# A change to a kernel

A Trainium2 kernel in raw Bass. Each change is traced through the code before it is run; then its result is given, and at the end why.

## The inputs

The reference program's inputs, by name, type and shape:

~~~text
x: float32 [8192, 128]
adj: int32 [8192, 8192]
L0_gnn_W: float32 [128, 128]
L0_gnn_a: float32 [256, 1]
L1_gnn_W: float32 [128, 128]
L1_gnn_a: float32 [64, 1]
L1_gnn_gamma: float32 [128]
L1_gnn_beta: float32 [128]
L2_gnn_W: float32 [128, 128]
L2_gnn_b: float32 [128]
L3_gnn_W_w: float32 [128, 128]
L3_gnn_W_b: float32 [128]
L3_gnn_a: float32 [256, 1]
~~~

## The kernel

This version passes the check below. Parts that the changes do not touch are left out, as marked.

~~~python
import concourse.bass as bass
from concourse import mybir
from contextlib import ExitStack
from math import exp
F32 = mybir.dt.float32
F16 = mybir.dt.float16
F8 = mybir.dt.float8e5
I32 = mybir.dt.int32
U8 = mybir.dt.uint8
U16 = mybir.dt.uint16
ALU = mybir.AluOpType
ACT = mybir.ActivationFunctionType
AX = mybir.AxisListType
RMAX = bass.bass_isa.ReduceOp.max
P = 128
BW = 2048
BANK = 512
SLOTS = 4
QR = 4
CAP = 80.0
EPS = 1e-5
CODE_SCALE = 40.0
CODE_BIAS = 0.4054651 - CODE_SCALE
BIT_GT0 = 5
BIT_EQ1 = 1
BIT_2_M7 = 13
MR = 2
PLACES = {
    "attention": {"project_1": 0, "project_2": 3, "project_3": 6, "residual_1": 4, "residual_2": 7,
                  "residual_3": 10, "mean_rows_a": 12, "mean_rows_b": 14, "means_0": 16, "deviations_0a": 17,
                  "deviations_0b": 19, "scales_0": 22, "normalize_0a": 23, "normalize_0b": 25, "store": 27,
                  "finish_0": 28, "split": 30},
    "mask": {"project_1": 0, "project_2": 2, "project_3": 4, "residual_1": 4, "residual_2": 6,
             "residual_3": 8, "mean_rows_a": 9, "mean_rows_b": 9, "means_0": 10, "deviations_0a": 11,
             "deviations_0b": 11, "scales_0": 13, "normalize_0a": 14, "normalize_0b": 14, "own_norm": 16,
             "means_1": 17, "deviations_1a": 17, "deviations_1b": 17, "scales_1": 20, "normalize_1a": 21,
             "normalize_1b": 21, "put": 15, "s2": 16, "turn": 14, "turned": 17, "s1_rows": 18, "s1_stored": 19,
             "finish_0": 17, "finish_1": 23, "split": 23},
    "tail": {"put": 0, "turn": 0, "turned": 4, "s1_rows": 4, "s1_stored": 8, "finish_0": 6},
    "mean_0": {"mean": 17, "mean_copied": 22},
# ... lines 41 to 43 left out
PLACES_OF_TURN = {"attention": QR * SLOTS, "mask": QR * SLOTS // 2}
GT = 3
EB = 3
PROJECTIONS = 3
SPLIT = 4096.0
def graph_layers(nc, x, x_t, adj, w0, w0_t, a0, w1, gamma, beta, w2_t, b2, w3, w3_t, a3, b3, out):
    N, D = x.shape
    NT = N // P
    NB = N // BW
    BT = BW // P
    NQ = NT // SLOTS
    TURNS = NQ // QR
    BK = BW // BANK
    NG = -(-BT // GT)
    with ExitStack() as ctx:
        def sb(name, shape, dt):
            return ctx.enter_context(nc.sbuf_tensor(name, shape, dt))
        def sem(name):
            return ctx.enter_context(nc.semaphore(name))
        code_dram = nc.dram_tensor("code_dram", [NB * NT, P, BW], U8, kind="Internal").ap()
        code_quads = code_dram.rearrange("(n s) p w -> n p s w", s=SLOTS)
        x_in = sb("x_in", [P, NT, D], F32)
# ... lines 66 to 70 left out
        prob = sb("prob", [P, SLOTS, BW], F32)
# ... lines 72 to 83 left out
        sq3 = sq[:, :].rearrange("p (t d) -> p t d", d=D)
        x_t_sb = [prob[:, 3, :], res[:, :, :].rearrange("p t d -> p (t d)"), sq[:, :], sums_t[:, :]]
# ... lines 86 to 88 left out
        ones = sb("ones", [P, P], F32)
        s2_row = sb("s2_row", [P, D], F32)
        eps_c = sb("eps_c", [P, 1], F32)
        minus_1 = sb("minus_1", [P, 1], F32)
# ... lines 93 to 96 left out
        w_tr = [prob[:, 2, n * D:(n + 1) * D] for n in range(2)]
        gamma_b = sb("gamma_b", [P, D], F32)
        beta_b = sb("beta_b", [P, D], F32)
        a_cols = sb("a_cols", [P, 4], F32)
        b3_col = sb("b3_col", [P, 1], F32)
        b2_row = sb("b2_row", [1, D], F32)
        b3_wide = prob[:, 2, 2 * D:3 * D]
        a2_wide = prob[:, 2, 3 * D:4 * D]
        b3_b = sb("b3_b", [P, D], F32)
        sv0 = sb("sv0", [P, 2], F32)
        c3 = sb("c3", [P, 1], F32)
        s_nat = sb("s_nat", [P, NT, 2], F32)
        x_part = sb("x_part", [P, NB, D], F32)
        mean_b = sb("mean_b", [P, D], F32)
# ... lines 111 to 114 left out
        v_nat = sb("v_nat", [P, NT], F32)
        v_mean = sb("v_mean", [P, NT], F32)
        den = sb("den", [P, 4, BT], F32)
        s2_rel = den[:, :, :].rearrange("p a t -> p (a t)")
        stat = sb("stat", [P, 5, BT], F32)
        acc = ctx.enter_context(nc.psum_tensor("acc", [P, BK, BANK], F32))
        epi = [ctx.enter_context(nc.psum_tensor(f"epi{n}", [P, BANK], F32)) for n in range(EB)]
        small = ctx.enter_context(nc.psum_tensor("small", [P, BANK], F32))
        banks = [e[:, :] for e in epi] + [small[:, :]]
        SNAT = small[:, 16:16 + 2 * BT].rearrange("p (t c) -> p t c", c=2)
        MEAN = small[:, 128:256]
        COL = small[:, 256:257]
        weights_in = sem("weights_in")
        x_loaded = sem("x_loaded")
        x_t_in = [sem(f"x_t_in{n}") for n in range(4)]
        consts_ready = sem("consts_ready")
        fold_ready = sem("fold_ready")
        fold_products = sem("fold_products")
        s1_wide_ready = sem("s1_wide_ready")
        weights_ready = sem("weights_ready")
        h_ready = sem("h_ready")
        h_used = sem("h_used")
        s0_ready = sem("s0_ready")
        s0_used = sem("s0_used")
# ... lines 139 to 145 left out
        def of(layer, name):
            key = f"l{layer}_{name}"
            if key not in named:
                named[key] = sem(key)
            return named[key]
        LAYERS = (0, 1, 2, 3)
        ATTENTION = {0: 0.01, 3: 0.2}
        MEAN_ROWS = (0, 1, 3)
        LAYER_NORMS = {0: 1, 1: 2, 2: 1, 3: 1}
        def is_at(index, n):
            return isinstance(index, int) and index == n
        def kind(layer):
            return "attention" if layer in ATTENTION else "mask"
        def nothing():
            pass
        NOTHING = [nothing] * (QR * SLOTS)
        def at_places(layer, items):
            per_turn = PLACES_OF_TURN[kind(layer)]
            late = [[] for _ in range(max([place for place, _ in items] + [0]) // per_turn * per_turn + per_turn)]
            for place, piece in items:
                late[place].append(piece)
            return [(lambda those=those: [piece() for piece in those]) for those in late]
        def items(where, pieces):
            return [(PLACES[where][name], piece) for name, piece in pieces.items() if name in PLACES[where]]
        def placed(layer, pieces):
            return at_places(layer, items(kind(layer), pieces))
        def run(pieces, but=()):
            for name, piece in pieces.items():
                if name not in but:
                    piece()
        def blocks(eng, layer, quad, first_late, pieces, peel_last=False):
            per_turn = PLACES_OF_TURN[kind(layer)]
            per_quad = per_turn // QR
            def turn_of(ib, turn, late):
                for c in range(QR):
                    quad(ib, turn, c, late[c * per_quad:(c + 1) * per_quad])
# ... lines 182 to 199 left out
        def _(sp):
            for dst, src in ((w_raw[:, 0, :], w0), (w_tr[0], w0_t), (w_raw[:, 1, :], w1), (w_raw[:, 2, :], w2_t),
                             (w_raw[:, 3, :], w3), (w_tr[1], w3_t), (a_cols[:, 0:2], a0), (a_cols[:, 2:4], a3),
                             (b3_col[:, :], b3.rearrange("(d a) -> d a", a=1)),
                             (b2_row[:, :], b2.rearrange("(a d) -> a d", a=1)),
                             (b3_b[:, :], b3.partition_broadcast(P)),
                             (gamma_b[:, :], gamma.partition_broadcast(P)),
                             (beta_b[:, :], beta.partition_broadcast(P))):
                sp.dma_start(dst, src).then_inc(weights_in, 16)
            for n in range(NB):
                sp.dma_start(x_t_sb[n], x_t[:, n * BW:(n + 1) * BW]).then_inc(x_t_in[n], 16)
            sp.dma_start(x_in[:, :, :], x.rearrange("(t p) d -> p t d", p=P)).then_inc(x_loaded, 16)
            for k in range(SLOTS):
                sp.dma_start(adj_sb[:, k, :], adj[k]).then_inc(adj_in[k], 16)
            with sp.Fori(1, NB * NQ) as q:
                for k in range(SLOTS):
                    sp.wait_ge(of(0, "prob_ready"), (q - 1) * SLOTS + (k + 1))
                    sp.wait_ge(adj_coded, (q - 1) * SLOTS + (k + 1))
                    sp.dma_start(adj_sb[:, k, :], adj[q * SLOTS + k]).then_inc(adj_in[k], 16)
            for layer in (1, 2, 3):
                for c in range(QR):
                    if layer == 1:
                        sp.wait_ge(of(0, "prob_ready"), NB * NT - SLOTS + (c + 1))
                        sp.wait_ge(adj_coded, NB * NT - SLOTS + (c + 1))
                        if c == 0:
                            for k in range(SLOTS):
                                sp.wait_ge(code_stored[k], 16 * NB * NQ)
                    else:
                        sp.wait_ge(of(layer - 1, "mask_ready"), NB * NQ - QR + (c + 1))
                    sp.dma_start(quad_u8[:, c, :, :], code_quads[c]).then_inc(of(layer, f"code_in{c}"), 16)
                if layer == 1:
                    for k in range(SLOTS):
                        sp.wait_ge(code_stored[k], 16 * NB * NQ + 16)
                with sp.Fori(1, NB * TURNS) as turn:
                    for c in range(QR):
                        if layer in ATTENTION:
                            sp.wait_ge(of(layer, "prob_ready"), (turn - 1) * (QR * SLOTS) + (c + 1) * SLOTS)
                        else:
                            sp.wait_ge(of(layer, "mask_ready"), (turn - 1) * QR + (c + 1))
                        sp.dma_start(quad_u8[:, c, :, :], code_quads[turn * QR + c])\
                            .then_inc(of(layer, f"code_in{c}"), 16)
        @block.gpsimd
        def _(pool):
            nc.gpsimd.memset(ones[:, :], 1.0).then_inc(consts_ready, 1)
            nc.gpsimd.memset(eps_c[:, :], EPS).then_inc(consts_ready, 1)
            nc.gpsimd.memset(minus_1[:, :], -1.0).then_inc(consts_ready, 1)
            nc.gpsimd.memset(code_bias[:, :], CODE_BIAS).then_inc(consts_ready, 1)
            nc.gpsimd.memset(ident[:, :], 0.0).then_inc(consts_ready, 1)
            pool.wait_ge(consts_ready, 5)
            nc.gpsimd.affine_select(out=ident[:, :], in_=ident[:, :], compare_op=ALU.not_equal, fill=1.0, base=0,
                                    pattern=[[-1, P]], channel_multiplier=1).then_inc(consts_ready, 1)
            for layer in ATTENTION:
                pool.wait_ge(of(layer, "smax_ready"), 1)
                nc.gpsimd.partition_all_reduce(s_max[:, 1:2], s_max[:, 0:1], P, RMAX).then_inc(of(layer, "s_all"), 1)
        @block.scalar
        def _(act):
            def exps(layer):
                al = ATTENTION[layer]
                act.wait_ge(of(layer, "logs_ready"), 1)
                nc.scalar.activation(r_nat[:, :], s2_rel, ACT.Exp, scale=1.0 - al)\
                    .then_inc(of(layer, "exps_ready"), 1)
                nc.scalar.activation(v_nat[:, :], s2_rel, ACT.Exp, scale=al)\
                    .then_inc(of(layer, "exps_ready"), 1)
            def first_rows(g):
                act.wait_ge(of(0, "row_ready"), g + 1)
                src = acc[:, g, :] if g < BK else small[:, :]
                nc.scalar.activation(w_row[:, g * BANK:(g + 1) * BANK], src, ACT.Exp, scale=1.0 - ATTENTION[0],
                                     bias=w_bias[:, 0:1]).then_inc(of(0, "row_exps"), 1)
            def last_rows(ib):
                act.wait_ge(of(3, "s1_copied"), (ib + 2) * BK)
                nc.scalar.activation(w_row[:, ib * BW:(ib + 1) * BW], w_row[:, ib * BW:(ib + 1) * BW], ACT.Exp,
                                     scale=1.0 - ATTENTION[3], bias=w_bias[:, 0:1]).then_inc(of(3, "row_exps"), BK)
            def stationary(layer, j, k, count):
                act.wait_ge(of(layer, "prob_used"), count)
                src = x_in if layer == 0 else x_cur
                nc.scalar.activation(xs[:, k, 1:D], src[:, j, 1:D], ACT.Identity, scale=v_nat[:, j],
                                     bias=v_mean[:, j]).then_inc(of(layer, "xs_ready"), 1)
                nc.scalar.copy(xs[:, k, 0:1], v_nat[:, j]).then_inc(of(layer, "xs_ready"), 1)
            def take_sums(layer, ib):
                if layer in ATTENTION:
                    act.wait_ge(of(layer, "prob_used"), ib * NT + (NT + SLOTS))
                else:
                    act.wait_ge(quad_used, ((layer - 1) * NB + ib) * NQ + (NQ + MR))
                for b in range(BK):
                    nc.scalar.copy(sums_t[:, b * BANK:(b + 1) * BANK], acc[:, b, :])\
                        .then_inc(of(layer, "sums_ready"), 1)
            def pieces(layer, ib):
                norms = LAYER_NORMS[layer]
                def deviations(n, tiles):
                    act.wait_ge(of(layer, "means_ready"), ib * norms + (n + 1))
                    for t in tiles:
                        ins = nc.scalar.activation(sq3[:, t, :], res[:, t, :], ACT.Square, bias=stat[:, 0, t:t + 1],
                                                   accum_out=stat[:, 1, t:t + 1])
                    if tiles[-1] < BT - 1:
                        return
                    ins.then_inc(of(layer, "squared"), 1)
                    act.wait_ge(of(layer, "squared"), ib * norms + (n + 1))
                    nc.scalar.activation(stat[:, 2, :], stat[:, 1, :], ACT.Sqrt, scale=1.0 / D, bias=eps_c[:, 0:1])\
                        .then_inc(of(layer, "std_ready"), 1)
                def normalize(n, tiles):
                    act.wait_ge(of(layer, "scales_ready"), ib * norms + (n + 1))
                    to_x = layer == 0 or (layer == 1 and n == 1)
                    for t in tiles:
                        to = x_cur[:, bass.ds(ib * BT + t, 1), :].rearrange("p a d -> p (a d)") if to_x else res[:, t, :]
                        ins = nc.scalar.activation(to, res[:, t, :], ACT.Identity, scale=stat[:, 3, t:t + 1],
                                                   bias=stat[:, 4, t:t + 1])
                    if tiles[-1] == BT - 1:
                        ins.then_inc(of(layer, "x_stored" if to_x else "normed"), 1)
                def put_result():
                    act.wait_ge(of(layer, "normed"), ib + 1)
                    nc.scalar.copy(x_cur[:, bass.ds(ib * BT, BT), :], res[:, :, :]).then_inc(of(layer, "x_stored"), 1)
                def store():
                    act.wait_ge(of(layer, "normed"), ib + 1)
                    act.dma_start(out.rearrange("(b t p) d -> b p t d", p=P, t=BT)[ib], res[:, :, :])\
                        .then_inc(out_stored, 16)
                def turned():
                    act.wait_ge(of(2, "s2_summed"), ib + 1)
                    for g in range(BK):
                        act.wait_ge(of(layer, "tr_ready"), ib * BK + (g + 1))
                        nc.scalar.copy(sq[:, g * BANK:(g + 1) * BANK], banks[g])\
                            .then_inc(of(layer, "tr_copied"), 1)
                def s1_stored():
                    for g in range(BK):
                        act.wait_ge(of(3, "s1_ready"), ib * BK + (g + 1))
                        nc.scalar.copy(w_row[:, bass.ds(ib * BW + g * BANK, BANK)], banks[g])\
                            .then_inc(of(3, "s1_copied"), 1)
                def split():
                    act.wait_ge(of(layer, "x_stored"), ib + 2)
                    nc.scalar.activation(parts[layer + 1][:, bass.ds(ib, 1), 0, :, 1:D].rearrange("p b t d -> p (b t) d"),
                                         x_cur[:, bass.ds(ib * BT, BT), 1:D],
                                         ACT.Copy, scale=SPLIT).then_inc(of(layer + 1, "hi_ready"), 1)
                upper, lower = range(BT // 2), range(BT // 2, BT)
                late = {}
                for n in range(norms):
                    late[f"deviations_{n}a"] = lambda n=n: deviations(n, upper)
                    late[f"deviations_{n}b"] = lambda n=n: deviations(n, lower)
                    late[f"normalize_{n}a"] = lambda n=n: normalize(n, upper)
                    late[f"normalize_{n}b"] = lambda n=n: normalize(n, lower)
                if layer == 2:
                    late.update(put=put_result, turned=turned, s1_stored=s1_stored)
                else:
                    late.update({"store": store} if layer == 3 else {"split": split})
                return late
            def attention_quad(layer, ib, turn, c, late):
                q = turn * QR + c
                for k in range(SLOTS):
                    step = ib * NT + q * SLOTS + k
                    j = bass.ds(q * SLOTS + k, 1)
                    if layer == 0:
                        act.wait_ge(adj_in[k], (ib * NQ + q) * 16 + 16)
                        act.wait_ge(code_stored[k], (ib * NQ + q) * 16 + 16)
                    stationary(layer, j, k, step + 1)
# ... lines 352 to 368 left out
            def mask_quad(layer, ib, turn, c, late):
                if c == 0 and is_at(turn, 0) and not is_at(ib, 0):
                    take_sums(layer, ib - 1)
                late[0]()
                late[1]()
# ... lines 374 to 401 left out
        def _(dve):
            count = [0]
            def link(ins):
                count[0] += 1
                ins.then_inc(dve_chain, 1)
                dve.wait_ge(dve_chain, count[0])
            def prepare_weights():
                dve.wait_ge(consts_ready, 6)
                nc.vector.tensor_copy(fold_t[:, :], ident[:, :]).then_inc(fold_ready, 1)
                nc.vector.tensor_copy(proj[0][:, 0:D], ident[:, :]).then_inc(fold_ready, 1)
                dve.wait_ge(fold_ready, 2)
                nc.vector.memset(fold_t[0:1, :], -1.0).then_inc(fold_ready, 1)
                nc.vector.memset(proj[0][:, 0:1], -1.0).then_inc(fold_ready, 1)
                dve.wait_ge(fold_ready, 4)
                nc.vector.memset(fold_t[0:1, 0:1], 0.0).then_inc(fold_ready, 1)
                nc.vector.memset(proj[0][0:1, 0:1], 0.0).then_inc(fold_ready, 1)
                for n in range(4):
                    link(nc.vector.tensor_copy(proj[n][:, D:D + 1], ident[:, 0:1]))
                dve.wait_ge(weights_in, 16 * 13)
                nc.vector.tensor_scalar(b3_wide, ones[:, :], b3_col[:, 0:1], None, ALU.mult).then_inc(fold_ready, 1)
                nc.vector.tensor_scalar(a2_wide, ones[:, :], a_cols[:, 3:4], None, ALU.mult).then_inc(fold_ready, 1)
                dve.wait_ge(fold_products, 1)
                link(nc.vector.tensor_scalar(proj[1][:, 0:D], epi[0][:, 0:D], 1.0 / SPLIT, None, ALU.mult))
                link(nc.vector.tensor_scalar(proj[2][:, 0:D], epi[0][:, D:2 * D], 1.0 / SPLIT, None, ALU.mult))
                link(nc.vector.tensor_copy(proj[3][:, 0:D], epi[0][:, 2 * D:3 * D]))
                link(nc.vector.tensor_copy(proj[2][0:1, 0:D], b2_row[:, :]))
                link(nc.vector.tensor_copy(proj[3][0:1, 0:D], b3_b[0:1, :]))
                nc.vector.tensor_scalar(s1_wide[0][:, :], ones[:, :], epi[1][:, 0:1], None, ALU.mult)\
                    .then_inc(s1_wide_ready, 1)
                link(nc.vector.memset(sv0[:, 1:2], 1.0 / D))
                link(nc.vector.tensor_copy(sv0[:, 0:1], epi[1][:, 1:2]))
                link(nc.vector.tensor_copy(s2_row[:, :], epi[1][:, D:2 * D]))
                nc.vector.tensor_scalar(s1_wide[3][:, :], ones[:, :], epi[1][:, 2:3], None, ALU.mult)\
                    .then_inc(s1_wide_ready, 1)
                nc.vector.tensor_reduce(c3[:, :], epi[1][:, 4:6], AX.X, ALU.add).then_inc(weights_ready, 1)
            def first_s():
                for ib in range(NB):
                    dve.wait_ge(s0_ready, ib + 1)
                    nc.vector.tensor_copy(s_nat[:, ib * BT:(ib + 1) * BT, :], SNAT).then_inc(s0_used, 1)
            def add_h(n):
                if n == 0:
                    dve.wait_ge(x_loaded, 16)
                dve.wait_ge(h_ready, n + 1)
                nc.vector.tensor_tensor(x_cur[:, 4 * n:4 * n + 4, :], epi[n % EB][:, :].rearrange("p (t d) -> p t d", d=D),
                                        x_in[:, 4 * n:4 * n + 4, :], ALU.add).then_inc(h_used, 1)
            def sum_x(ib):
                nc.vector.tensor_reduce(x_part[:, ib, :], x_in[:, ib * BT:(ib + 1) * BT, :].rearrange("p t d -> p d t"),
                                        AX.X, ALU.add).then_inc(of(0, "sum_ready"), 1)
            def mean_pieces(layer):
                def column_copied():
                    dve.wait_ge(of(layer, "col_ready"), 1)
                    nc.vector.tensor_scalar(t_wide, ones[:, :], COL, 1.0 / N, ALU.mult, ALU.mult)\
                        .then_inc(of(layer, "col_copied"), 1)
                def mean_copied():
                    dve.wait_ge(of(layer, "mean_product"), 1)
                    if layer == 3:
                        ins = nc.vector.tensor_tensor(mean_b[:, :], MEAN, b3_b[:, :], ALU.add)
                    elif layer == 1:
                        ins = nc.vector.tensor_copy(mean_b[:, :], MEAN)
                    else:
                        ins = nc.vector.tensor_scalar(mean_b[:, :], MEAN, 1.0 / N, None, ALU.mult)
                    ins.then_inc(of(layer, "mean_ready"), 1)
                    dve.wait_ge(of(layer, "mean_ready"), 1)
                return {"column_copied": column_copied, "mean_copied": mean_copied} if layer \
                    else {"mean_copied": mean_copied}
            def cap_row(layer, ib):
                dve.wait_ge(of(layer, "row_exps"), (ib + 1) * BK)
                nc.vector.tensor_scalar(w_row[:, ib * BW:(ib + 1) * BW], w_row[:, ib * BW:(ib + 1) * BW], exp(CAP), None,
                                        ALU.min).then_inc(of(layer, "row_capped"), 1)
            def attention_rows(layer):
                al = ATTENTION[layer]
                if layer == 0:
                    dve.wait_ge(s0_used, NB)
                else:
                    dve.wait_ge(of(2, "s2_summed"), NB)
                nc.vector.tensor_reduce(s_max[:, 0:1], s_nat[:, :, 0], AX.X, ALU.max)\
                    .then_inc(of(layer, "smax_ready"), 1)
                if layer == 0:
                    for n in range(BK):
                        add_h(n)
                dve.wait_ge(of(layer, "s_all"), 1)
                if layer == 0:
                    nc.vector.tensor_scalar(w_bias[:, :], s_max[:, 1:2], 1.0 - al, None, ALU.mult)
                else:
                    nc.vector.tensor_scalar(w_bias[:, :], s_max[:, 1:2], c3[:, 0:1], 1.0 - al, ALU.add, ALU.mult)
                nc.vector.tensor_scalar(s2_rel, s_nat[:, :, 0], s_max[:, 1:2], None, ALU.subtract)\
                    .then_inc(of(layer, "logs_ready"), 1)
                dve.wait_ge(of(layer, "exps_ready"), 2)
                if layer == 0:
                    nc.vector.scalar_tensor_tensor(v_mean[:, :], v_nat[:, :], -1.0, s_nat[:, :, 1], ALU.mult,
                                                   ALU.mult).then_inc(of(layer, "bias_ready"), 1)
                else:
                    nc.vector.memset(v_mean[:, :], 0.0).then_inc(of(layer, "bias_ready"), 1)
                cap_row(layer, 0)
            CHAIN = {0: 19, 1: 24, 2: 12, 3: 19}
            def pieces(layer, ib):
                done = [0]
                mean_rows = layer in MEAN_ROWS
                norms = LAYER_NORMS[layer]
                def mark(ins):
                    done[0] += 1
                    ins.then_inc(of(layer, "chain"), 1)
                def tie(ins):
                    mark(ins)
                    dve.wait_ge(of(layer, "chain"), ib * CHAIN[layer] + done[0])
                def residual(groups):
                    t0, t1 = groups[0] * GT, min(groups[-1] * GT + GT, BT)
                    for g in groups:
                        dve.wait_ge(of(layer, "proj_ready"), ib * NG + (g + 1))
                        n = min(GT, BT - g * GT)
                        mark(nc.vector.tensor_copy(
                            den[:, 0, g * GT:g * GT + n],
                            epi[g % EB][:, 0:n * (D + 1)].rearrange("p (k c) -> p k c", c=D + 1)[:, :, D]))
                    dve.wait_ge(of(layer, "chain"), ib * CHAIN[layer] + done[0])
                    full = 0
                    if mean_rows:
                        tie(nc.vector.tensor_scalar(den[:, 1, t0:t1], den[:, 0, t0:t1], 0.0, None, ALU.is_equal))
                        tie(nc.vector.tensor_tensor(den[:, 2, t0:t1], den[:, 0, t0:t1], den[:, 1, t0:t1], ALU.add))
                        full = 2
                    tie(nc.vector.reciprocal(den[:, 3, t0:t1], den[:, full, t0:t1]))
                    if groups[0] == 0:
                        if layer == 3:
                            dve.wait_ge(out_stored, ib * 16 + 16)
                        else:
                            dve.wait_ge(of(layer, "x_stored"), ib + 1)
                    for g in groups:
                        for t in range(g * GT, min(g * GT + GT, BT)):
                            k = t - g * GT
                            src = epi[g % EB][:, k * (D + 1):k * (D + 1) + D]
                            if layer == 1:
                                ins = nc.vector.tensor_scalar(res[:, t, :], src, den[:, 3, t:t + 1], None, ALU.mult)
                            else:
                                ins = nc.vector.scalar_tensor_tensor(
                                    res[:, t, :], src, den[:, 3, t:t + 1],
                                    x_cur[:, bass.ds(ib * BT + t, 1), :].rearrange("p a d -> p (a d)"), ALU.mult, ALU.add)
                        ins.then_inc(of(layer, "proj_read"), 1)
                def take_mean_a():
                    dve.wait_ge(of(layer, "proj_read"), ib * NG + (NG + EB))
                    tie(nc.vector.tensor_tensor(sq3, den[:, 1, :].unsqueeze(2).to_broadcast([P, BT, D]),
                                                mean_b[:, :].unsqueeze(1).to_broadcast([P, BT, D]), ALU.mult))
                def take_mean_b():
                    tie(nc.vector.tensor_tensor(res[:, :, :], res[:, :, :], sq3, ALU.add))
                def means(n):
                    if n == 0:
                        dve.wait_ge(of(layer, "proj_read"), ib * NG + (NG + EB))
                    tie(nc.vector.tensor_reduce(stat[:, 4, :], res[:, :, :], AX.X, ALU.add))
                    nc.vector.tensor_scalar(stat[:, 0, :], stat[:, 4, :], -1.0 / D, None, ALU.mult)\
                        .then_inc(of(layer, "means_ready"), 1)
                def scales(n):
                    dve.wait_ge(of(layer, "std_ready"), ib * norms + (n + 1))
                    tie(nc.vector.reciprocal(stat[:, 3, :], stat[:, 2, :]))
                    nc.vector.tensor_tensor(stat[:, 4, :], stat[:, 3, :], stat[:, 0, :], ALU.mult)\
                        .then_inc(of(layer, "scales_ready"), 1)
                def own_norm():
                    dve.wait_ge(of(layer, "normed"), ib + 1)
                    tie(nc.vector.tensor_tensor(res[:, :, :], res[:, :, :],
                                                gamma_b[:, :].unsqueeze(1).to_broadcast([P, BT, D]), ALU.mult))
                    tie(nc.vector.tensor_tensor(res[:, :, :], res[:, :, :],
                                                beta_b[:, :].unsqueeze(1).to_broadcast([P, BT, D]), ALU.add))
                    tie(nc.vector.tensor_tensor(res[:, :, :], res[:, :, :], x_cur[:, bass.ds(ib * BT, BT), :], ALU.add))
                def next_s2():
                    dve.wait_ge(of(2, "normed"), ib + 1)
                    tie(nc.vector.tensor_tensor(sq3, res[:, :, :], s2_row[:, :].unsqueeze(1).to_broadcast([P, BT, D]),
                                                ALU.mult))
                    nc.vector.tensor_reduce(s_nat[:, bass.ds(ib * BT, BT), 0:1].rearrange("p t a -> p (t a)"), sq3, AX.X,
                                            ALU.add).then_inc(of(2, "s2_summed"), 1)
                def finish():
                    if layer + 1 in MEAN_ROWS:
                        dve.wait_ge(of(layer, "x_stored"), ib + 2)
                        nc.vector.tensor_reduce(x_part[:, bass.ds(ib, 1), :].rearrange("p a d -> p (a d)"),
                                                x_cur[:, bass.ds(ib * BT, BT), :].rearrange("p t d -> p d t"),
                                                AX.X, ALU.add).then_inc(of(layer + 1, "sum_ready"), 1)
                    assert done[0] == CHAIN[layer], (layer, done[0])
                def split():
                    dve.wait_ge(of(layer + 1, "hi_ready"), ib + 1)
                    hi_lo = parts[layer + 1][:, bass.ds(ib, 1), :, :, :].rearrange("p b h t d -> p (b h) t d")
                    for h in range(2):
                        nc.vector.tensor_scalar(hi_lo[:, h, :, 0:1], ones[:, 0:BT].unsqueeze(2), 1.0 - h, None, ALU.mult)
                    nc.vector.scalar_tensor_tensor(hi_lo[:, 1, :, 1:D], x_cur[:, bass.ds(ib * BT, BT), 1:D], SPLIT,
                                                   hi_lo[:, 0, :, 1:D], ALU.mult, ALU.subtract)\
                        .then_inc(of(layer + 1, "lo_ready"), 1)
                late = {f"residual_{n + 1}": lambda n=n: residual(range(n * NG // PROJECTIONS, (n + 1) * NG // PROJECTIONS))
                        for n in range(PROJECTIONS)}
                if mean_rows:
                    late.update(mean_rows_a=take_mean_a, mean_rows_b=take_mean_b)
                late.update(means_0=lambda: means(0), scales_0=lambda: scales(0))
                if norms == 2:
                    late.update(own_norm=own_norm, means_1=lambda: means(1), scales_1=lambda: scales(1))
                if layer == 2:
                    late["s2"] = next_s2
                late[f"finish_{norms - 1}"] = finish
# ... lines 593 to 613 left out
            def codes_in(layer, ib, turn, c):
                dve.wait_ge(of(layer, f"code_in{c}"), (ib * TURNS + turn) * 16 + 16)
# ... lines 616 to 664 left out
                    last_of_2 = pieces(layer, NB - 1)
                    run(last_of_2, but=PLACES["tail"])
        @block.tensor
        def _(pe):
            def prepare_weights():
                pe.wait_ge(weights_in, 16 * 13)
                pe.wait_ge(fold_ready, 8)
                for n in range(3):
                    nc.tensor.matmul(epi[0][:, n * D:(n + 1) * D], fold_t[:, :], w_raw[:, n + 1, :], start=True, stop=True)
                nc.tensor.matmul(epi[1][:, 0:2], w_tr[0], a_cols[:, 0:2], start=True, stop=True)
                nc.tensor.matmul(epi[1][:, 2:4], w_tr[1], a_cols[:, 2:4], start=True, stop=True)
                nc.tensor.matmul(epi[1][:, 4:6], b3_wide, a_cols[:, 2:4], start=True, stop=True)
                nc.tensor.matmul(epi[1][:, D:2 * D], a2_wide, w_tr[1], start=True, stop=True)\
                    .then_inc(fold_products, 1)
                pe.wait_ge(weights_ready, 1)
            def row_product(g):
                pe.wait_ge(s1_wide_ready, 1)
                if g >= BK:
                    pe.wait_ge(s0_used, NB)
                    pe.wait_ge(of(0, "row_exps"), g)
                b = g % BK
                nc.tensor.matmul(acc[:, b, :] if g < BK else small[:, :], s1_wide[0][:, :],
                                 x_t_sb[g // BK][:, b * BANK:(b + 1) * BANK], start=True, stop=True)\
                    .then_inc(of(0, "row_ready"), 1)
            def first_s():
                for ib in range(NB):
                    pe.wait_ge(x_t_in[ib], 16)
                    if ib == 0:
                        for g in range(BK):
                            row_product(g)
                    if ib:
                        pe.wait_ge(s0_used, ib)
                    for t in range(BT):
                        mm = nc.tensor.matmul(SNAT[:, t, :], x_t_sb[ib][:, t * P:(t + 1) * P], sv0[:, :],
                                              start=True, stop=True)
                    mm.then_inc(s0_ready, 1)
            def h_products(n):
                if n >= EB:
                    pe.wait_ge(h_used, n - EB + 1)
                for k in range(4):
                    t = n % BK * 4 + k
                    mm = nc.tensor.matmul(epi[n % EB][:, k * D:(k + 1) * D], x_t_sb[n // BK][:, t * P:(t + 1) * P],
                                          w_raw[:, 0, :], start=True, stop=True)
                mm.then_inc(h_ready, 1)
            def mean_pieces(layer):
                def column():
                    pe.wait_ge(of(layer, "sum_ready"), NB)
                    if layer == 3:
                        pe.wait_ge(of(3, "s1_copied"), NB * BK + BK)
                    for b in range(NB):
                        mm = nc.tensor.matmul(COL, x_part[:, b, :], ones[:, 0:1], start=(b == 0), stop=(b == NB - 1))
                    mm.then_inc(of(layer, "col_ready"), 1)
                def mean():
                    if layer == 0:
                        pe.wait_ge(of(0, "sum_ready"), NB)
                        pe.wait_ge(of(0, "row_exps"), NB * BK)
                        for b in range(NB):
                            mm = nc.tensor.matmul(MEAN, ones[:, :], x_part[:, b, :], start=(b == 0), stop=(b == NB - 1))
                    else:
                        pe.wait_ge(of(layer, "col_copied"), 1)
                        mm = nc.tensor.matmul(MEAN, t_wide, w_raw[:, layer, :], start=True, stop=True)
                    mm.then_inc(of(layer, "mean_product"), 1)
                return {"column": column, "mean": mean} if layer else {"mean": mean}
            def pieces(layer, ib):
                def project(groups):
                    if groups[0] == 0:
                        pe.wait_ge(of(layer, "sums_ready"), ib * BK + 2 * BK)
                        if layer == 2:
                            pe.wait_ge(of(3, "s1_copied"), ib * BK + BK)
                    for g in groups:
                        pe.wait_ge(of(layer, "proj_read"), ib * NG + (g + 1))
                        for t in range(g * GT, min(g * GT + GT, BT)):
                            k = t - g * GT
                            mm = nc.tensor.matmul(epi[g % EB][:, k * (D + 1):(k + 1) * (D + 1)],
                                                  sums_t[:, t * P:(t + 1) * P], proj[layer][:, :], start=True, stop=True)
                        mm.then_inc(of(layer, "proj_ready"), 1)
                def turn():
                    pe.wait_ge(of(layer, "normed"), ib + 1)
                    for g in range(BK):
                        for k in range(4):
                            mm = nc.tensor.transpose(banks[g][:, k * P:(k + 1) * P], res[:, g * 4 + k, :], ident[:, :])
                        mm.then_inc(of(layer, "tr_ready"), 1)
                def s1_rows():
                    pe.wait_ge(of(layer, "tr_copied"), ib * BK + BK)
                    for g in range(BK):
                        nc.tensor.matmul(banks[g], s1_wide[3][:, :], sq[:, g * BANK:(g + 1) * BANK],
                                         start=True, stop=True).then_inc(of(3, "s1_ready"), 1)
                late = {f"project_{n + 1}": lambda n=n: project(range(n * NG // PROJECTIONS, (n + 1) * NG // PROJECTIONS))
                        for n in range(PROJECTIONS)}
                if layer == 2:
                    late.update(turn=turn, s1_rows=s1_rows)
                return late
# ... lines 757 to 799 left out
                pe.sem_inc(of(layer, "proj_read"), EB)
# ... lines 801 to 816 left out
_LAYOUT = {
# ... lines 818 to 828 left out
def kernel(**inputs):
# ... lines 830 to 836 left out
    for name, lay in _LAYOUT.items():
        a = _np.ascontiguousarray(lay(inputs))
        arrays[f"in_{name}"] = a
        args.append(nc.dram_tensor(f"in_{name}", a.shape, _mybir.dt.from_np(a.dtype), kind="ExternalInput").ap())
    out = nc.dram_tensor("out_0", inputs["x"].shape, _mybir.dt.float32, kind="ExternalOutput").ap()
# ... lines 842 to 845 left out
~~~

## The check

Each version is built for the chip and then run in the instruction-level simulator with its race detector on. The run must end, and the outputs must be finite and agree with the reference within bounds. A version can fail by a data race, a semaphore race, a deadlock, NaN or inf, wrong values, a read of memory that it has not written, or a refusal by the build. The simulator fills memory that was never written with NaN and refuses most reads of bytes that still belong to an earlier tile. The race detector takes semaphore waits and drains, with what follows from them, as order. Queue order serves between TensorE's matmuls and transposes, except in the row-tile case below; on another engine it does not order a compute instruction's write after an earlier compute instruction's read, whatever the distance. It also counts as data races, when nothing orders them, two engines on one PSUM bank and 32-partition quadrant, reads included; two matmuls from different row tiles of one tiling mode into one bank and quadrant; and two Pool instructions in which different Q7 cores both read or both write the same 16 partitions, the cores being counted from each operand's start partition. A wait on an engine's compute instruction covers its earlier compute instructions. Most reads of SBUF or PSUM bytes last written under another tensor's name are refused, padding included.

## Change 1, to the kernel above

~~~diff
--- before.py
+++ after.py
@@ -27,11 +27,11 @@
 MR = 2
 PLACES = {
     "attention": {"project_1": 0, "project_2": 3, "project_3": 6, "residual_1": 4, "residual_2": 7,
-                  "residual_3": 10, "mean_rows_a": 12, "mean_rows_b": 14, "means_0": 16, "deviations_0a": 17,
+                  "residual_3": 10, "spread_mean": 12, "take_mean": 14, "means_0": 16, "deviations_0a": 17,
                   "deviations_0b": 19, "scales_0": 22, "normalize_0a": 23, "normalize_0b": 25, "store": 27,
                   "finish_0": 28, "split": 30},
     "mask": {"project_1": 0, "project_2": 2, "project_3": 4, "residual_1": 4, "residual_2": 6,
-             "residual_3": 8, "mean_rows_a": 9, "mean_rows_b": 9, "means_0": 10, "deviations_0a": 11,
+             "residual_3": 8, "spread_mean": 8, "take_mean": 9, "means_0": 10, "deviations_0a": 11,
              "deviations_0b": 11, "scales_0": 13, "normalize_0a": 14, "normalize_0b": 14, "own_norm": 16,
              "means_1": 17, "deviations_1a": 17, "deviations_1b": 17, "scales_1": 20, "normalize_1a": 21,
              "normalize_1b": 21, "put": 15, "s2": 16, "turn": 14, "turned": 17, "s1_rows": 18, "s1_stored": 19,
@@ -101,7 +101,9 @@
         b3_col = sb("b3_col", [P, 1], F32)
         b2_row = sb("b2_row", [1, D], F32)
         b3_wide = prob[:, 2, 2 * D:3 * D]
-        a2_wide = prob[:, 2, 3 * D:4 * D]
+        a2_wide = [prob[:, 2, n * D:(n + 1) * D] for n in (3, 4)]
+        s2_row0 = prob[:, 2, 5 * D:6 * D]
+        x_s2 = prob[:, 0:2, :].rearrange("p s (t d) -> p (s t) d", d=D)
         b3_b = sb("b3_b", [P, D], F32)
         sv0 = sb("sv0", [P, 2], F32)
         c3 = sb("c3", [P, 1], F32)
@@ -121,11 +123,11 @@
         epi = [ctx.enter_context(nc.psum_tensor(f"epi{n}", [P, BANK], F32)) for n in range(EB)]
         small = ctx.enter_context(nc.psum_tensor("small", [P, BANK], F32))
         banks = [e[:, :] for e in epi] + [small[:, :]]
-        SNAT = small[:, 16:16 + 2 * BT].rearrange("p (t c) -> p t c", c=2)
+        SNAT = [small[:, (1 + n) * 2 * BT:(2 + n) * 2 * BT].rearrange("p (t c) -> p t c", c=2) for n in range(2)]
         MEAN = small[:, 128:256]
         COL = small[:, 256:257]
         weights_in = sem("weights_in")
-        x_loaded = sem("x_loaded")
+        x_loaded = [sem(f"x_loaded{half}") for half in range(2)]
         x_t_in = [sem(f"x_t_in{n}") for n in range(4)]
         consts_ready = sem("consts_ready")
         fold_ready = sem("fold_ready")
@@ -206,11 +208,20 @@
                              (gamma_b[:, :], gamma.partition_broadcast(P)),
                              (beta_b[:, :], beta.partition_broadcast(P))):
                 sp.dma_start(dst, src).then_inc(weights_in, 16)
-            for n in range(NB):
+            def load_x_t(n):
                 sp.dma_start(x_t_sb[n], x_t[:, n * BW:(n + 1) * BW]).then_inc(x_t_in[n], 16)
-            sp.dma_start(x_in[:, :, :], x.rearrange("(t p) d -> p t d", p=P)).then_inc(x_loaded, 16)
+            def load_x(half):
+                tiles = slice(half * NT // 2, (half + 1) * NT // 2)
+                sp.dma_start(x_in[:, tiles, :], x.rearrange("(t p) d -> p t d", p=P)[:, tiles, :])\
+                    .then_inc(x_loaded[half], 16)
+            load_x_t(0)
+            load_x(1)
+            load_x_t(1)
+            load_x(0)
             for k in range(SLOTS):
                 sp.dma_start(adj_sb[:, k, :], adj[k]).then_inc(adj_in[k], 16)
+            for n in range(2, NB):
+                load_x_t(n)
             with sp.Fori(1, NB * NQ) as q:
                 for k in range(SLOTS):
                     sp.wait_ge(of(0, "prob_ready"), (q - 1) * SLOTS + (k + 1))
@@ -255,6 +266,8 @@
         def _(act):
             def exps(layer):
                 al = ATTENTION[layer]
+                if layer:
+                    nc.scalar.activation(v_nat[:, 0:1], minus_1[:, 0:1], ACT.Exp)
                 act.wait_ge(of(layer, "logs_ready"), 1)
                 nc.scalar.activation(r_nat[:, :], s2_rel, ACT.Exp, scale=1.0 - al)\
                     .then_inc(of(layer, "exps_ready"), 1)
@@ -328,8 +341,13 @@
                     nc.scalar.activation(parts[layer + 1][:, bass.ds(ib, 1), 0, :, 1:D].rearrange("p b t d -> p (b t) d"),
                                          x_cur[:, bass.ds(ib * BT, BT), 1:D],
                                          ACT.Copy, scale=SPLIT).then_inc(of(layer + 1, "hi_ready"), 1)
+                def spread_mean():
+                    act.wait_ge(of(layer, "proj_read"), ib * NG + (NG + EB))
+                    for t in range(BT):
+                        ins = nc.scalar.activation(sq3[:, t, :], mean_b[:, :], ACT.Copy, scale=den[:, 1, t:t + 1])
+                    ins.then_inc(of(layer, "mean_spread"), 1)
                 upper, lower = range(BT // 2), range(BT // 2, BT)
-                late = {}
+                late = {"spread_mean": spread_mean} if layer in MEAN_ROWS else {}
                 for n in range(norms):
                     late[f"deviations_{n}a"] = lambda n=n: deviations(n, upper)
                     late[f"deviations_{n}b"] = lambda n=n: deviations(n, lower)
@@ -419,7 +437,9 @@
                     link(nc.vector.tensor_copy(proj[n][:, D:D + 1], ident[:, 0:1]))
                 dve.wait_ge(weights_in, 16 * 13)
                 nc.vector.tensor_scalar(b3_wide, ones[:, :], b3_col[:, 0:1], None, ALU.mult).then_inc(fold_ready, 1)
-                nc.vector.tensor_scalar(a2_wide, ones[:, :], a_cols[:, 3:4], None, ALU.mult).then_inc(fold_ready, 1)
+                for n in range(2):
+                    nc.vector.tensor_scalar(a2_wide[n], ones[:, :], a_cols[:, 2 * n + 1:2 * n + 2], None, ALU.mult)\
+                        .then_inc(fold_ready, 1)
                 dve.wait_ge(fold_products, 1)
                 link(nc.vector.tensor_scalar(proj[1][:, 0:D], epi[0][:, 0:D], 1.0 / SPLIT, None, ALU.mult))
                 link(nc.vector.tensor_scalar(proj[2][:, 0:D], epi[0][:, D:2 * D], 1.0 / SPLIT, None, ALU.mult))
@@ -431,16 +451,25 @@
                 link(nc.vector.memset(sv0[:, 1:2], 1.0 / D))
                 link(nc.vector.tensor_copy(sv0[:, 0:1], epi[1][:, 1:2]))
                 link(nc.vector.tensor_copy(s2_row[:, :], epi[1][:, D:2 * D]))
+                link(nc.vector.tensor_copy(s2_row0, epi[1][:, 2 * D:3 * D]))
                 nc.vector.tensor_scalar(s1_wide[3][:, :], ones[:, :], epi[1][:, 2:3], None, ALU.mult)\
                     .then_inc(s1_wide_ready, 1)
                 nc.vector.tensor_reduce(c3[:, :], epi[1][:, 4:6], AX.X, ALU.add).then_inc(weights_ready, 1)
             def first_s():
-                for ib in range(NB):
+                half = NT // 2
+                dve.wait_ge(x_loaded[1], 16)
+                link(nc.vector.tensor_tensor(x_s2, x_in[:, half:, :], s2_row0.unsqueeze(1).to_broadcast([P, half, D]),
+                                             ALU.mult))
+                nc.vector.tensor_reduce(s_nat[:, half:, 0:1].rearrange("p t a -> p (t a)"), x_s2, AX.X, ALU.add)
+                link(nc.vector.tensor_reduce(s_nat[:, half:, 1:2].rearrange("p t a -> p (t a)"), x_in[:, half:, :], AX.X,
+                                             ALU.add))
+                link(nc.vector.tensor_scalar(s_nat[:, half:, 1:2], s_nat[:, half:, 1:2], 1.0 / D, None, ALU.mult))
+                for ib in range(NB // 2):
                     dve.wait_ge(s0_ready, ib + 1)
-                    nc.vector.tensor_copy(s_nat[:, ib * BT:(ib + 1) * BT, :], SNAT).then_inc(s0_used, 1)
+                    nc.vector.tensor_copy(s_nat[:, ib * BT:(ib + 1) * BT, :], SNAT[ib]).then_inc(s0_used, 1)
             def add_h(n):
                 if n == 0:
-                    dve.wait_ge(x_loaded, 16)
+                    dve.wait_ge(x_loaded[0], 16)
                 dve.wait_ge(h_ready, n + 1)
                 nc.vector.tensor_tensor(x_cur[:, 4 * n:4 * n + 4, :], epi[n % EB][:, :].rearrange("p (t d) -> p t d", d=D),
                                         x_in[:, 4 * n:4 * n + 4, :], ALU.add).then_inc(h_used, 1)
@@ -471,7 +500,7 @@
             def attention_rows(layer):
                 al = ATTENTION[layer]
                 if layer == 0:
-                    dve.wait_ge(s0_used, NB)
+                    dve.wait_ge(s0_used, NB // 2)
                 else:
                     dve.wait_ge(of(2, "s2_summed"), NB)
                 nc.vector.tensor_reduce(s_max[:, 0:1], s_nat[:, :, 0], AX.X, ALU.max)\
@@ -493,7 +522,7 @@
                 else:
                     nc.vector.memset(v_mean[:, :], 0.0).then_inc(of(layer, "bias_ready"), 1)
                 cap_row(layer, 0)
-            CHAIN = {0: 19, 1: 24, 2: 12, 3: 19}
+            CHAIN = {0: 18, 1: 23, 2: 12, 3: 18}
             def pieces(layer, ib):
                 done = [0]
                 mean_rows = layer in MEAN_ROWS
@@ -535,11 +564,9 @@
                                     res[:, t, :], src, den[:, 3, t:t + 1],
                                     x_cur[:, bass.ds(ib * BT + t, 1), :].rearrange("p a d -> p (a d)"), ALU.mult, ALU.add)
                         ins.then_inc(of(layer, "proj_read"), 1)
-                def take_mean_a():
+                def take_mean():
                     dve.wait_ge(of(layer, "proj_read"), ib * NG + (NG + EB))
-                    tie(nc.vector.tensor_tensor(sq3, den[:, 1, :].unsqueeze(2).to_broadcast([P, BT, D]),
-                                                mean_b[:, :].unsqueeze(1).to_broadcast([P, BT, D]), ALU.mult))
-                def take_mean_b():
+                    dve.wait_ge(of(layer, "mean_spread"), ib + 1)
                     tie(nc.vector.tensor_tensor(res[:, :, :], res[:, :, :], sq3, ALU.add))
                 def means(n):
                     if n == 0:
@@ -583,7 +610,7 @@
                 late = {f"residual_{n + 1}": lambda n=n: residual(range(n * NG // PROJECTIONS, (n + 1) * NG // PROJECTIONS))
                         for n in range(PROJECTIONS)}
                 if mean_rows:
-                    late.update(mean_rows_a=take_mean_a, mean_rows_b=take_mean_b)
+                    late["take_mean"] = take_mean
                 late.update(means_0=lambda: means(0), scales_0=lambda: scales(0))
                 if norms == 2:
                     late.update(own_norm=own_norm, means_1=lambda: means(1), scales_1=lambda: scales(1))
@@ -668,39 +695,40 @@
         def _(pe):
             def prepare_weights():
                 pe.wait_ge(weights_in, 16 * 13)
-                pe.wait_ge(fold_ready, 8)
+                pe.wait_ge(fold_ready, 9)
                 for n in range(3):
                     nc.tensor.matmul(epi[0][:, n * D:(n + 1) * D], fold_t[:, :], w_raw[:, n + 1, :], start=True, stop=True)
                 nc.tensor.matmul(epi[1][:, 0:2], w_tr[0], a_cols[:, 0:2], start=True, stop=True)
                 nc.tensor.matmul(epi[1][:, 2:4], w_tr[1], a_cols[:, 2:4], start=True, stop=True)
                 nc.tensor.matmul(epi[1][:, 4:6], b3_wide, a_cols[:, 2:4], start=True, stop=True)
-                nc.tensor.matmul(epi[1][:, D:2 * D], a2_wide, w_tr[1], start=True, stop=True)\
+                nc.tensor.matmul(epi[1][:, 2 * D:3 * D], a2_wide[0], w_tr[0], start=True, stop=True)
+                nc.tensor.matmul(epi[1][:, D:2 * D], a2_wide[1], w_tr[1], start=True, stop=True)\
                     .then_inc(fold_products, 1)
                 pe.wait_ge(weights_ready, 1)
             def row_product(g):
                 pe.wait_ge(s1_wide_ready, 1)
                 if g >= BK:
-                    pe.wait_ge(s0_used, NB)
+                    pe.wait_ge(x_t_in[g // BK], 16)
+                    pe.wait_ge(s0_used, NB // 2)
                     pe.wait_ge(of(0, "row_exps"), g)
                 b = g % BK
                 nc.tensor.matmul(acc[:, b, :] if g < BK else small[:, :], s1_wide[0][:, :],
                                  x_t_sb[g // BK][:, b * BANK:(b + 1) * BANK], start=True, stop=True)\
                     .then_inc(of(0, "row_ready"), 1)
             def first_s():
-                for ib in range(NB):
+                for ib in range(NB // 2):
                     pe.wait_ge(x_t_in[ib], 16)
                     if ib == 0:
                         for g in range(BK):
                             row_product(g)
-                    if ib:
-                        pe.wait_ge(s0_used, ib)
                     for t in range(BT):
-                        mm = nc.tensor.matmul(SNAT[:, t, :], x_t_sb[ib][:, t * P:(t + 1) * P], sv0[:, :],
+                        mm = nc.tensor.matmul(SNAT[ib][:, t, :], x_t_sb[ib][:, t * P:(t + 1) * P], sv0[:, :],
                                               start=True, stop=True)
                     mm.then_inc(s0_ready, 1)
             def h_products(n):
                 if n >= EB:
                     pe.wait_ge(h_used, n - EB + 1)
+                pe.wait_ge(x_t_in[n // BK], 16)
                 for k in range(4):
                     t = n % BK * 4 + k
                     mm = nc.tensor.matmul(epi[n % EB][:, k * D:(k + 1) * D], x_t_sb[n // BK][:, t * P:(t + 1) * P],
~~~

### Trace

1. The diff, hunk by hunk.
- `PLACES`: `mean_rows_a/b` become `spread_mean` and `take_mean` (attention 12, 14; mask 8, 9).
- `a2_wide` becomes two views of `prob[:, 2]`; new views `s2_row0` (`prob[:, 2, 5D:6D]`) and `x_s2` (`prob[:, 0:2]`).
- `SNAT` becomes two column ranges of the PSUM tensor `small`; `x_loaded` becomes two semaphores.
- SP: the loads are reordered, `x_in` arrives in halves, `x_t_sb[2]` and `x_t_sb[3]` load after `adj_sb`.
- ACT `exps`: an extra Exp into `v_nat[:, 0:1]` for layer 3.
- ACT: new `spread_mean` writes `sq3`, new semaphore `mean_spread`.
- DVE `prepare_weights`: one more `fold_ready` increment, a copy into `s2_row0`.
- DVE `first_s`: the upper half of `s_nat` is computed on DVE; the PSUM copies cover `NB // 2` blocks.
- `add_h` waits `x_loaded[0]`; `attention_rows` waits `s0_used >= NB // 2`; `CHAIN` drops by 1 for layers 0, 1, 3; `take_mean` replaces two pieces.
- PE: `fold_ready` 9; one more matmul into `epi[1]`; `x_t_in` waits added to `row_product` and `h_products`; `pe.wait_ge(s0_used, ib)` removed from `first_s`.

2. Sizes. `BT = 2048 // 128 = 16`, `BK = 4`, `NG = 6`. `x_t_sb` has four entries and `den` viewed as `s2_rel` has 4 × 16 = 64 columns, so `NB = 4`, `NT = 64`. `MEAN` has 128 columns, so `D = 128`. `x_s2` holds 2 × 2048 / 128 = 32 tiles, equal to `half = 32`.

3. `fold_ready`. DVE gives 2 + 2 + 2 = 6, then `b3_wide` 7, then the two `a2_wide` 8 and 9. The PE wait for 9 matches. The views in `prob[:, 2]` are columns 0:256 (`w_tr`), 256:384, 384:512, 512:640 and 640:768, all disjoint and all under the name `prob`.

4. The new matmul into `epi[1][:, 256:384]`. It is a single group with `start=True, stop=True`, so clearing the written-bits of the bank loses no partial sum. It computes the sum over k of `a_cols[k, 1] * w0_t[k, c]` on every partition, the same vector that `epi[1][:, 1:2]` holds as a column for `sv0[:, 0:1]`. The increment of `fold_products` sits on the following matmul and covers it. DVE reads the range after `dve.wait_ge(fold_products, 1)`, and the `link` orders the write of `s2_row0` before its read in `first_s`.

5. DVE `first_s`, upper half. `x_in[:, 32:, :]` is read after `x_loaded[1] >= 16`, which is `load_x(1)`, tiles 32:64. The product into `x_s2` is linked before the first reduce. That reduce has no increment, but the next linked instruction's wait covers it before `s_max` reads `s_nat[:, :, 0]`. Column 1 is a sum times `1/D`, which equals the product with `sv0[:, 1:2] = 1/D`. Both inputs of the `tensor_tensor` are SBUF and start at partition 0. Later writers of `prob[:, 0:2]` lie in left-out parts, those of `attention_quad` and `adjacency_quad` among them.

6. `SNAT` columns. With `2 * BT = 32`, `SNAT[0]` is `small[:, 32:64]` and `SNAT[1]` is `small[:, 64:96]`. They are disjoint in address, and clear of `MEAN` and `COL`. But `small` is `[P, BANK]` fp32, 512 values, one 2 KiB bank. Both ranges span all 128 partitions, so they share every quadrant of that bank.

7. Does anything separate PE's writes of `SNAT[1]` from DVE's read of `SNAT[0]`? The PE loop by hand:
- `ib = 0`: wait `x_t_in[0]`; `row_product(0..3)` into `acc`, waiting only on `s1_wide_ready` since `g < BK`; 16 matmuls into `small[:, 32:64]`; `s0_ready` becomes 1.
- `ib = 1`: wait `x_t_in[1]`, a DMA semaphore; 16 matmuls into `small[:, 64:96]`; `s0_ready` becomes 2.

The DVE loop:
- `ib = 0`: `dve.wait_ge(s0_ready, 1)`, copy from `SNAT[0]`, `s0_used` becomes 1.
- `ib = 1`: `dve.wait_ge(s0_ready, 2)`, copy from `SNAT[1]`, `s0_used` becomes 2.

DVE's first copy follows PE's first 16 matmuls and waits for nothing from trip 1. PE's trip 1 formerly held `if ib: pe.wait_ge(s0_used, ib)`, which the diff removes. `load_x_t(1)` is issued by SP with no wait, so `x_t_in[1]` carries no order from DVE. The DVE work before the loop waits on `x_loaded[1]` and `dve_chain` only, which delays the copy in time without ordering it. The read of `small[:, 32:64]` by DVE and the writes of `small[:, 64:96]` by PE are therefore unordered in both directions. The Trainium skill, "PSUM — Partial Sum Buffer", states that two engines on one bank and quadrant collide even at different addresses, and that guards must go by bank and quadrant. The check counts such a pair as a data race. Both loops are printed in full.

8. Later users of `small`. `row_product(g >= 4)` waits `s0_used >= 2`, which both DVE copies give, and `row_exps >= g`. That closes it. `attention_rows` waits for the same 2, the final value.

9. Deferred `x_t` loads. `h_products(n)` now waits `x_t_in[n // 4]`, so n = 8 waits load 2 and n = 15 waits load 3. `row_product` does likewise with `g // 4`. SP issues both loads before its first wait, so no cycle forms. `add_h(0)` waits `x_loaded[0]`, and DVE has passed `x_loaded[1]` in `first_s`. The call order of `sum_x` is left out.

10. `CHAIN`. Layer 0: six marks, 3 × 3 ties in `residual`, `take_mean` 1, `means` 1, `scales` 1, total 18. Layer 1 adds `own_norm` 3, `means_1` 1, `scales_1` 1, total 23. The assert holds.

11. `spread_mean`. For `ib = 0` it waits `proj_read >= 9`: the 3 from `pe.sem_inc` and six groups. That follows DVE's write of `den[:, 1]`. `take_mean` waits `mean_spread >= ib + 1` before reading `sq3`; `deviations` overwrites `sq3` after `means_ready`, which follows the tied add. The next block's write of `den[:, 1]` follows `take_mean` on DVE. `mean_b` is ordered provided `mean_copied` precedes `residual_3` on DVE; that placement is partly left out. A Copy with a per-partition scale reads SBUF only; on a builder limit for it the Trainium skill does not say.

12. The extra Exp in `exps(3)` writes `v_nat[:, 0:1]`, and the real Exp writes `v_nat[:, :]` with only `logs_ready` between, a DVE semaphore. No wait on ACT's own completion is printed between these two writes, so a second race is possible, but it lies at layer 3.

13. Weighing. Counts, shapes and values agree in steps 3 to 5 and 8 to 11. The pair in step 7 lacks an order on every schedule and arises in the prologue of layer 0, before anything in steps 11 and 12. A build refusal has no support in the printed lines. The forecast is a data race on the bank of `small`, between DVE's copy from `SNAT[0]` and PE's matmuls into `SNAT[1]`.

Verdict before the run: it fails with a data race (chance of passing: 6 in 100).

### Result

The version failed with a data race.

~~~text
PsumBankConflict: PSUM bank conflict (core 0): DVE READ(small) and the earlier PE WRITE(small) both use PSUM bank 7, partitions 0-31, and nothing orders them: the earlier instruction is PE instruction #44 and engine DVE is only synchronized with PE instructions through #28.
Prior Instruction I-7255 :  PE Matmult out=[dt.float32@small_set+94:[[512, 128], [1, 2]]] in=[dt.float32@sv0_set:[[2, 128], [1, 2]], dt.float32@res_set+1920:[[2048, 128], [1, 128]]] start_tensor_calc=True stop_tensor_calc=True tile_size=(128, 128) tile_position=(0, 0)  update:S[s0_ready]++1
Current Instruction I-4088 : DVE TensorCopy wait:S[s0_ready]>=1 out=[dt.float32@s_nat_set:[[128, 128], [1, 32]]] in=[dt.float32@small_set+32:[[512, 128], [1, 32]]]  update:S[s0_used]++1
~~~

## Trying a fix

Step 7 found it: PE #44 ends `SNAT[1]` (column 94), while DVE's copy from column 32 is synchronized through #28, `SNAT[0]`'s last matmul. Restoring the removed `s0_used` wait orders bank 7. Step 12's two unordered writes of `v_nat` get an ACT completion wait too.

~~~diff
--- before.py
+++ after.py
@@ -268,5 +268,7 @@
                 al = ATTENTION[layer]
                 if layer:
-                    nc.scalar.activation(v_nat[:, 0:1], minus_1[:, 0:1], ACT.Exp)
+                    nc.scalar.activation(v_nat[:, 0:1], minus_1[:, 0:1], ACT.Exp)\
+                        .then_inc(of(layer, "exp_warmed"), 1)
+                    act.wait_ge(of(layer, "exp_warmed"), 1)
                 act.wait_ge(of(layer, "logs_ready"), 1)
                 nc.scalar.activation(r_nat[:, :], s2_rel, ACT.Exp, scale=1.0 - al)\
@@ -722,4 +724,6 @@
                         for g in range(BK):
                             row_product(g)
+                    if ib:
+                        pe.wait_ge(s0_used, ib)
                     for t in range(BT):
                         mm = nc.tensor.matmul(SNAT[ib][:, t, :], x_t_sb[ib][:, t * P:(t + 1) * P], sv0[:, :],
~~~

PE's second group starts only after DVE's first copy, which needs only `s0_ready` 1 and `x_loaded[1]`, so no cycle forms; the final `s0_used` stays 2. The second edit adds one semaphore, reached by ACT's own instruction, and cannot block. The reordered loads, the `prob` views and `spread_mean` meet left-out lines, where a fault hidden so far could show. The printed orders and counts agree, so passing is likely. Chance of passing: 77 in 100.

The patched version passed the check.

The run confirms that the restored `s0_used` wait cures the race. The patched version was not run on a chip. The forecast's "needs only `s0_ready` 1 and `x_loaded[1]`" is false: `link` also waits on `dve_chain`, and DVE's `prepare_weights` comes first with its own waits. None of these needs PE's second group, so there is still no cycle. The wait takes back one part of the change: PE's second group again follows DVE's first copy, and with it DVE's upper-half work. One copy after both groups, behind `s0_ready` 2, would also order the bank if `s0_used` still reached 2. The `exp_warmed` edit, never run alone, is not proven necessary.

## Why change 1 failed

The check and the Trainium skill, "PSUM — Partial Sum Buffer", decide it: two engines on one bank and quadrant must be ordered, even at disjoint columns. Before the change, `if ib: pe.wait_ge(s0_used, ib)` held each later group of PE's matmuls until the copy of the group before it had completed. A chip is exposed too: the same page says an overlap raises `PSUM_COLLISION` and mostly corrupts the read. Whether the two overlap in time there was not tested.

The trace in hindsight. Steps 6 and 7 decided it, and both hold.

Steps 5, 9 and 11 rested partly on left-out lines and said so. The passing run shows that the build accepts the Copy with a per-partition scale, the doubt of step 11. The kernel before the change already passes a per-partition scale to an activation, in `stationary` and `normalize`, though with `ACT.Identity`. Step 12 was put only as a possibility, and no run decides it.

To carry over. When a PSUM staging area is split into column ranges so that a PE wait on the reader can be dropped, check whether the ranges lie in one bank and quadrant. If they do, disjoint columns give no protection, and the reader must be ordered, before or after, against every PE write to that bank and quadrant.
